# A change to a kernel

A Trainium2 kernel in raw Bass. Each change is traced through the code before it is run; then its result is given, and at the end why.

## The inputs

From the reference program:

~~~python
kernel_name = 'mk_adj_preln_d2_adj_r2_4e5a16'
_drawn_inputs = setup_inputs
def setup_inputs(seed: int=0):
    np.random.seed(seed)
    _w = jnp.asarray
    def _rec_inputs():
        import jax
        import jax.numpy as jnp
        _gk = jax.random.key(seed)
        x = -0.000929 + 1 * jax.random.normal(jax.random.fold_in(_gk, 1), (8192, 128), jnp.float32)
        _w = (1.0 + jnp.arange(8192, dtype=jnp.float32)) ** (-0.5)
        _w = _w / _w.mean()
        _pij = jnp.clip(0.000488281 * _w[:, None] * _w[None, :], 0.0, 1.0)
        _a = jax.random.uniform(jax.random.fold_in(_gk, 2), (8192, 8192)) < _pij
        _a = jnp.logical_or(_a, jnp.eye(8192, dtype=bool))
        _af = _a.astype(jnp.float32)
        _af = _af * jax.random.uniform(jax.random.fold_in(_gk, 3), (8192, 8192), jnp.float32, 0.05, 1)
        adj = _af
        return (x, adj)
    x, adj = _rec_inputs()
    def _L0_gnn_setup():
        import jax, jax.numpy as jnp
        import numpy as np
        CUTOFF = 0.5
        key = jax.random.key(seed)
        k_z, k_d, k_w, k_mu, k_sg = jax.random.split(key, 5)
        N, D_IN, D_OUT = (4096, 128, 128)
        z = jax.random.normal(k_z, (N, D_IN), dtype=jnp.float32)
        dist_matrix = jax.random.uniform(k_d, (N, N), dtype=jnp.float32)
        W = jax.random.normal(k_w, (D_IN, D_OUT), dtype=jnp.float32)
        B = jnp.zeros((D_OUT,), dtype=jnp.float32)
        mu = jax.random.normal(k_mu, (1,), dtype=jnp.float32)
        sigma = jax.random.normal(k_sg, (1,), dtype=jnp.float32)
        return {'z': z, 'dist_matrix': dist_matrix, 'W': W, 'B': B, 'mu': mu, 'sigma': sigma}
    _L0_gnn_all = _L0_gnn_setup()
    _L0_gnn_in = {k: v for k, v in _L0_gnn_all.items() if k in ('W', 'B', 'mu', 'sigma')}
    del _L0_gnn_all
    def _L1_gnn_setup():
        import jax, jax.numpy as jnp
        import numpy as np
        N = 4096
        C_IN = 128
        C_OUT = 128
        key = jax.random.key(seed)
        k1, k2, k3, k4 = jax.random.split(key, 4)
        x = jax.random.normal(k1, (N, C_IN), dtype=jnp.float32)
        adj = jax.random.uniform(k2, (N, N), dtype=jnp.float32)
        mask = jax.random.uniform(k3, (N, N), dtype=jnp.float32)
        W = jax.random.normal(k4, (C_OUT, C_IN), dtype=jnp.float32) * (1.0 / np.sqrt(C_IN))
        return {'x': x, 'adj': adj, 'mask': mask, 'W': W}
    _L1_gnn_all = _L1_gnn_setup()
    _L1_gnn_in = {k: v for k, v in _L1_gnn_all.items() if k in ('W',)}
    del _L1_gnn_all
    return {'x': x, 'adj': adj, 'L0_gnn_W': _L0_gnn_in['W'], 'L0_gnn_B': _L0_gnn_in['B'], 'L0_gnn_mu': _L0_gnn_in['mu'], 'L0_gnn_sigma': _L0_gnn_in['sigma'], 'L1_gnn_W': _L1_gnn_in['W']}
def setup_inputs(seed=0):
    import zlib
    import numpy as np
    out = dict(_drawn_inputs(seed))
    spreads = {'L0_gnn_B': (0.0, 0.8)}
    factors = {'L0_gnn_W': 7.581}
    for name, (base, spread) in spreads.items():
        noise = np.random.default_rng([zlib.crc32(name.encode()), seed]).standard_normal(out[name].shape)
        drawn = base * np.exp(spread * noise) if base else spread * noise
        out[name] = jnp.asarray(drawn.astype(out[name].dtype))
    for name, factor in factors.items():
        out[name] = (out[name] * factor).astype(out[name].dtype)
    return out
~~~

## The kernel

This version passes the check below.

~~~python
from contextlib import ExitStack
import concourse.bass as bass
from concourse import mybir
ALU = mybir.AluOpType
ACT = mybir.ActivationFunctionType
F32 = mybir.dt.float32
P = 128
D = 128
N = 8192
CHUNK = 512
NC = N // CHUNK
G = CHUNK // P
TILE = G * CHUNK
A_RING = 5
S_RING = 7
Q_RING = 3
XA_RING = 4
LN_EPS = 1e-5
CUTOFF = 0.5
TINY = 2.0 ** -60
QUOTA = [0, 4, 7, 9] + [12] * 12
S_STEPS = NC * NC
H2_STEP = 9
class Chain:
    def __init__(self, index, row, sources, final):
        self.index, self.row, self.sources, self.final = index, row, sources, final
class Item:
    def __init__(self, row, source, chain, step):
        self.row, self.source, self.chain, self.step = row, source, chain, step
        self.own = chain is None
def best_row(c, limit, done):
    found = None
    for row in range(NC):
        left = [J for J in range(limit) if (row, J) not in done]
        if row in (c - 1, c) or not left:
            continue
        key = (row < c, len(left), -row if row < c else row)
        if found is None or key > found[0]:
            found = key, row, left
    return found
def merged(a, b):
    out, n = [], len(a) + len(b)
    ia = 0
    for k in range(n):
        if (ia < len(a) and ia * n <= k * len(a)) or k - ia >= len(b):
            out.append(a[ia])
            ia += 1
        else:
            out.append(b[k - ia])
    return out
def make_plan():
    done, chains, items, order = set(), [], [], []
    for c in range(NC):
        own = [J for J in range(c) if (c, J) not in done][-QUOTA[c]:] if QUOTA[c] else []
        need = QUOTA[c] - len(own)
        late = []
        while need > 0:
            found = best_row(c, 1 if c == 1 else c - 1, done)
            if found is None:
                break
            _, row, left = found
            chain = Chain(len(chains), row, left[:need], False)
            chains.append(chain)
            late += [(row, J, chain) for J in chain.sources]
            need -= len(chain.sources)
            done.update((row, J) for J in chain.sources)
        done.update((c, J) for J in own)
        picked = merged([(c, J, None) for J in own[:-1]], late)
        if own:
            picked.append((c, own[-1], None))
        if c == 1:
            picked = picked[-1:] + picked[:-1]
            places = [H2_STEP + 2 * k for k in range(len(picked))]
        else:
            places = [(2 * k + 1) * NC // (2 * len(picked)) for k in range(len(picked))]
        at = dict(zip(places, picked))
        rest = iter(J for J in range(NC) if J not in own)
        order.append([at[i][1] if i in at and at[i][2] is None else next(rest) for i in range(NC)])
        items += [Item(row, J, chain, c * NC + i) for i, (row, J, chain) in sorted(at.items())]
    ends = []
    for row in range(NC):
        chain = Chain(len(chains), row, [J for J in range(NC) if (row, J) not in done], True)
        chains.append(chain)
        ends.append(chain)
    tail = [(ch, J) for ch in ends[:2] for J in ch.sources[:-1]]
    tail += [(ch, ch.sources[-1]) for ch in ends[:2]]
    tail += [(ch, J) for ch in ends[2:] for J in ch.sources]
    items += [Item(ch.row, J, ch, S_STEPS + k) for k, (ch, J) in enumerate(tail)]
    return chains, items, order
CHAINS, ITEMS, ORDER = make_plan()
STEPS = S_STEPS + len([it for it in ITEMS if it.step >= S_STEPS])
AT_STEP = [[] for _ in range(STEPS + 8)]
for m, it in enumerate(ITEMS):
    it.m = m
    AT_STEP[it.step].append(it)
LOADS = []
S_LOAD = [None] * S_STEPS
for s in range(STEPS):
    if s < S_STEPS:
        S_LOAD[s] = len(LOADS)
        LOADS.append((s, None))
    for it in AT_STEP[s]:
        if it.own:
            it.load = S_LOAD[s]
            LOADS[it.load] = (s, it)
        else:
            it.load = len(LOADS)
            LOADS.append((None, it))
Q_COUNT = {"dve": 0, "act": 0}
for it in ITEMS:
    if it.step >= S_STEPS:
        it.by = "act" if it.m % 2 else "dve"
    else:
        it.by = "act" if it.m % 4 == 3 and it.row != it.source else "dve"
    if it.row == it.source:
        it.by = "dve"
    Q_COUNT[it.by] += 1
    it.squares = Q_COUNT[it.by]
for it in ITEMS:
    peers = [x for x in ITEMS if x.chain is it.chain and x.row == it.row]
    it.first, it.last = it is peers[0], it is peers[-1]
OWN_LAST = {it.row: it.m for it in ITEMS if it.own and it.last}
for ch in CHAINS:
    mine = [it for it in ITEMS if it.chain is ch]
    ch.begin, ch.end, ch.last_m = mine[0].step, mine[-1].step, mine[-1].m
    ch.before = [x for x in CHAINS[:ch.index] if x.row == ch.row]
EVENTS = sorted([(ch.end + 2, 1, ch.row, ch) for ch in CHAINS if not ch.final]
                + [(NC * (c + 1) + 4, 0, c, None) for c in range(NC)], key=lambda e: e[:3])
STORES = {}
for n, (_, _, row, ch) in enumerate(EVENTS):
    STORES.setdefault(row, []).append((n, ch))
def state_before(ch):
    found = None
    for n, other in STORES[ch.row]:
        if other is ch:
            break
        if ch.final or n < [k for k, o in STORES[ch.row] if o is ch][0]:
            found = n
    return found
def prior_of(c):
    mine = [n for n, ch in STORES[c]]
    k = [ch for n, ch in STORES[c]].index(None)
    return mine[k - 1] if k else None
EVENT_INDEX = {(row, None if ch is None else ch.index): n for n, (_, _, row, ch) in enumerate(EVENTS)}
PRIORS = [c for c in range(NC) if prior_of(c) is not None]
def gnn_program(nc, xT, adjT, W0, B0, mu, sigma, W1T, outT):
    with ExitStack() as ctx:
        def sb(name, shape):
            return ctx.enter_context(nc.sbuf_tensor(name, shape, F32))
        def bank(name):
            return ctx.enter_context(nc.psum_tensor(name, [P, CHUNK], F32))
        def sem(name):
            return ctx.enter_context(nc.semaphore(name))
        acc_dram = nc.dram_tensor("acc_dram", [D, N], F32).ap()
        h1 = sb("h1", [P, NC * G, D])
        h2 = sb("h2", [P, NC * G, D])
        rings = sb("rings", [P, (A_RING + Q_RING + S_RING) * TILE])
        a_ring, q_ring, s_ring = 0, A_RING, A_RING + Q_RING
        x_buf = [sb(f"x_buf{n}", [D, CHUNK]) for n in range(2)]
        xa_buf = [sb(f"xa_buf{n}", [D, CHUNK]) for n in range(XA_RING)]
        square_buf = [sb("square_buf", [D, CHUNK]), xa_buf[0]]
        normed_buf = [sb("normed_buf", [D, CHUNK]), xa_buf[1]]
        rstd_buf = sb("rstd_buf", [D, CHUNK])
        y_buf = sb("y_buf", [D, CHUNK])
        rstd_columns = sb("rstd_columns", [P, NC * G])
        bias_rows = sb("bias_rows", [P, D])
        w0 = sb("w0", [D, D])
        w1 = sb("w1", [D, D])
        centre_w = sb("centre_w", [D, D])
        mean_of = sb("mean_of", [D, D])
        eye = sb("eye", [P, P])
        small = sb("small", [P, 16])
        mu_c, sigma_c, inv_mu, neg_2c, var2, inv_var2, neg_k, c_sq, exp_bias, tiny_c, eps_c = (
            small[:, n:n + 1] for n in range(11))
        p_l1 = [bank("p_l1a"), bank("p_l1b")]
        p_own = [bank("p_own0"), bank("p_own1")]
        p_x = [bank("p_x0"), bank("p_x1")]
        p_stat = bank("p_stat")
        p_proj = bank("p_proj")
        p_node_stat = [p_stat, p_x[0], p_x[1], p_own[1]]
        p_node_proj = [p_proj, p_own[0]]
        a_loaded = [sem(f"a_loaded{n}") for n in range(A_RING)]
        x_loaded = [sem("x_loaded0"), sem("x_loaded1")]
        weights_loaded = sem("weights_loaded")
        params_loaded = sem("params_loaded")
        param_step = sem("param_step")
        eye_zeroed = sem("eye_zeroed")
        eye_ready = sem("eye_ready")
        diag_marked = sem("diag_marked")
        premasked = sem("premasked")
        ln_done = sem("ln_done")
        recip_done = sem("recip_done")
        squared = sem("squared")
        sens_done = sem("sens_done")
        s_used = sem("s_used")
        q_plain = sem("q_plain")
        q_by = {"dve": sem("q_by_dve"), "act": sem("q_by_act")}
        q_used = sem("q_used")
        node_centred = sem("node_centred")
        node_squared = sem("node_squared")
        node_var = sem("node_var")
        node_log = sem("node_log")
        node_rstd = sem("node_rstd")
        node_relu = sem("node_relu")
        node_projected = sem("node_projected")
        h1_ready = sem("h1_ready")
        x1_added = sem("x1_added")
        row_centred = sem("row_centred")
        row_squared = sem("row_squared")
        row_var = sem("row_var")
        row_log = sem("row_log")
        row_rstd = sem("row_rstd")
        row_normed = sem("row_normed")
        row_projected = sem("row_projected")
        h2_ready = sem("h2_ready")
        prior_added = sem("prior_added")
        y_ready = sem("y_ready")
        y_stored = sem("y_stored")
        prior_loaded = sem("prior_loaded")
        xa_loaded = [sem(f"xa_loaded{n}") for n in range(XA_RING)]
        xa_added = sem("xa_added")
        xa_stored = [sem(f"xa_stored{n}") for n in range(XA_RING)]
        def tile(ring, slot):
            return rings[:, (ring + slot) * TILE:(ring + slot + 1) * TILE]
        def block_of(ring, slot, g):
            start = (ring + slot) * TILE + g * CHUNK
            return rings[:, start:start + CHUNK]
        def diagonal(ring, slot):
            start = (ring + slot) * TILE
            v = rings[:, start:start + G * (CHUNK + P)]
            return v.rearrange("p (g n) -> p g n", g=G)[:, :, 0:P]
        def columns(dram, c):
            return dram[:, c * CHUNK:(c + 1) * CHUNK]
        def a_rounds(load):
            return 16 * (load // A_RING + 1)
        block = ctx.enter_context(nc.Block())
        @block.sync
        def _(sp):
            def load_tile(n):
                if n >= A_RING:
                    s, it = LOADS[n - A_RING]
                    if s is not None:
                        sp.wait_ge(premasked, s + 1)
                    if it is not None:
                        sp.wait_ge(q_by[it.by], it.squares)
                s, it = LOADS[n]
                row, J = (s // NC, ORDER[s // NC][s % NC]) if s is not None else (it.row, it.source)
                sp.dma_start(tile(a_ring, n % A_RING), adjT[row * NC + J, :, :]).then_inc(
                    a_loaded[n % A_RING], 16)
            def load_nodes(n):
                if n >= 2:
                    sp.wait_ge(node_centred, n - 1)
                sp.dma_start(x_buf[n % 2][:, :], columns(xT, n)).then_inc(x_loaded[n % 2], 16)
            def load_residual(c):
                if c < 2:
                    sp.wait_ge(node_centred, NC)
                else:
                    sp.wait_ge(row_centred, c - 1)
                if c == 2:
                    sp.wait_ge(y_stored, 16)
                if c > 2:
                    sp.wait_ge(y_ready, c - 2)
                sp.dma_start(x_buf[c % 2][:, :], columns(xT, c)).then_inc(x_loaded[c % 2], 16)
            def store_y(c):
                if c == 0:
                    sp.wait_ge(x1_added, 1)
                else:
                    sp.wait_ge(y_ready, c)
                sp.dma_start(columns(acc_dram, c), (x_buf[0] if c == 0 else y_buf)[:, :]).then_inc(
                    y_stored, 16)
            def wait_state(n):
                _, _, row, ch = EVENTS[n]
                if ch is None:
                    sp.wait_ge(y_stored, 16 * (row + 1))
                else:
                    sp.wait_ge(xa_stored[ch.index % XA_RING], 16 * (ch.index // XA_RING + 1))
            def load_prior(c):
                if c > 1:
                    sp.wait_ge(y_stored, 16 * c)
                wait_state(prior_of(c))
                sp.dma_start(y_buf[:, :], columns(acc_dram, c)).then_inc(prior_loaded, 16)
            def load_state(ch):
                if state_before(ch) is None:
                    return
                k = ch.index
                if k >= XA_RING:
                    sp.wait_ge(xa_stored[k % XA_RING], 16 * (k // XA_RING))
                wait_state(state_before(ch))
                sp.dma_start(xa_buf[k % XA_RING][:, :], columns(acc_dram, ch.row)).then_inc(
                    xa_loaded[k % XA_RING], 16)
            def store_chain(ch):
                sp.wait_ge(xa_added, ch.index + 1)
                sp.dma_start(columns(outT if ch.final else acc_dram, ch.row),
                             xa_buf[ch.index % XA_RING][:, :]).then_inc(xa_stored[ch.index % XA_RING], 16)
            load_tile(0)
            load_nodes(0)
            load_tile(1)
            load_nodes(1)
            sp.dma_start(mu_c, mu.partition_broadcast(P)).then_inc(params_loaded, 16)
            sp.dma_start(sigma_c, sigma.partition_broadcast(P)).then_inc(params_loaded, 16)
            sp.dma_start(w0[:, :], W0).then_inc(weights_loaded, 16)
            sp.dma_start(w1[:, :], W1T).then_inc(weights_loaded, 16)
            sp.dma_start(bias_rows[:, :], B0.partition_broadcast(P)).then_inc(weights_loaded, 16)
            n = 2
            for s in range(STEPS + 8):
                c, i = divmod(s, NC)
                for ch in CHAINS:
                    if s == ch.end + (3 if ch.final else 5):
                        store_chain(ch)
                if c >= 1 and i == 8 and c <= NC:
                    store_y(c - 1)
                if s == NC + 1:
                    load_residual(0)
                if i == 9 and 1 <= c < NC:
                    load_residual(c)
                if i == 10 and c in PRIORS:
                    load_prior(c)
                for ch in CHAINS:
                    if s == (ch.begin if ch.final else ch.end + 1):
                        load_state(ch)
                if s >= STEPS:
                    continue
                last = max([S_LOAD[s]] if s < S_STEPS else [], default=0)
                last = max([last] + [it.load for it in AT_STEP[s]])
                while n <= last:
                    load_tile(n)
                    n += 1
                if 2 <= s < NC:
                    load_nodes(s)
        @block.tensor
        def _(pe):
            def l1(t):
                c, i = divmod(t, NC)
                J = ORDER[c][i]
                if c == 0:
                    pe.wait_ge(h1_ready, J + 1)
                if i == 0 and c >= 2:
                    pe.wait_ge(x1_added, c - 1)
                pe.wait_ge(sens_done, t + 1)
                for g in range(G):
                    last = pe.matmul(p_l1[c % 2][:, :], h1[:, J * G + g, :], block_of(s_ring, t % S_RING, g),
                                     start=(i == 0 and g == 0), stop=(i == NC - 1 and g == G - 1))
                last.then_inc(s_used, 1)
            def l2(it):
                if it.first and it.own:
                    if it.row >= 3:
                        pe.wait_ge(y_ready, it.row - 2)
                elif it.first and it.chain.index >= 2:
                    pe.wait_ge(xa_added, it.chain.index - 1)
                pe.wait_ge(h2_ready, it.source + 1)
                pe.wait_ge(q_by[it.by], it.squares)
                out = p_own[it.row % 2] if it.own else p_x[it.chain.index % 2]
                for g in range(G):
                    last = pe.matmul(out[:, :], h2[:, it.source * G + g, :], block_of(q_ring, it.m % Q_RING, g),
                                     start=(it.first and g == 0), stop=(it.last and g == G - 1))
                last.then_inc(q_used, 1)
            def centre_nodes(n):
                pe.wait_ge(x_loaded[n % 2], 16 * (n // 2 + 1))
                if n >= 4:
                    pe.wait_ge(node_rstd, n - 3)
                pe.matmul(p_node_stat[n % 4][:, :], centre_w[:, :], x_buf[n % 2][:, :], start=True,
                          stop=True).then_inc(node_centred, 1)
            def node_variances(n):
                pe.wait_ge(node_squared, n + 1)
                for g in range(G):
                    last = pe.matmul(p_node_stat[n % 4][:, g:g + 1],
                                     square_buf[n % 2][:, g * P:(g + 1) * P], mean_of[:, 0:1],
                                     start=True, stop=True)
                last.then_inc(node_var, 1)
            def project_nodes(n):
                pe.wait_ge(node_relu, n + 1)
                if n == 0:
                    pe.wait_ge(weights_loaded, 48)
                if n >= 2:
                    pe.wait_ge(h1_ready, n - 1)
                for g in range(G):
                    last = pe.matmul(p_node_proj[n % 2][:, g * P:(g + 1) * P],
                                     normed_buf[n % 2][:, g * P:(g + 1) * P], w0[:, :],
                                     start=True, stop=True)
                last.then_inc(node_projected, 1)
            def centre_row(c):
                pe.wait_ge(x1_added, c + 1)
                if c >= 1:
                    pe.wait_ge(row_normed, c)
                pe.matmul(p_stat[:, :], centre_w[:, :], x_buf[c % 2][:, :], start=True,
                          stop=True).then_inc(row_centred, 1)
            def variance_row(c):
                pe.wait_ge(row_squared, c + 1)
                if c >= 1:
                    pe.wait_ge(h2_ready, c)
                pe.matmul(p_proj[:, :], mean_of[:, :], square_buf[0][:, :], start=True,
                          stop=True).then_inc(row_var, 1)
            def project_row(c):
                pe.wait_ge(row_normed, c + 1)
                for g in range(G):
                    last = pe.matmul(p_proj[:, g * P:(g + 1) * P],
                                     normed_buf[0][:, g * P:(g + 1) * P], w1[:, :],
                                     start=True, stop=True)
                last.then_inc(row_projected, 1)
            pe.wait_ge(param_step, 4)
            centre_nodes(0)
            for s in range(NC):
                if s + 1 < NC:
                    centre_nodes(s + 1)
                if s >= 2:
                    project_nodes(s - 2)
                if s >= 4:
                    l1(s - 4)
                node_variances(s)
            project_nodes(NC - 2)
            l1(NC - 4)
            project_nodes(NC - 1)
            for t in range(NC - 3, NC):
                l1(t)
            for s in range(NC + 3, STEPS + 8):
                c, i = divmod(s, NC)
                if i == 4 and c <= NC:
                    centre_row(c - 1)
                if i == 8 and c < NC or s == S_STEPS + 7:
                    project_row(c - 1)
                if s - 3 < S_STEPS:
                    l1(s - 3)
                if i == 6 and c <= NC:
                    variance_row(c - 1)
                if s - 1 < STEPS:
                    for it in AT_STEP[s - 1]:
                        l2(it)
        @block.vector
        def _(dve):
            steps = [0]
            def small_step(instruction):
                steps[0] += 1
                instruction.then_inc(param_step, 1)
                dve.wait_ge(param_step, steps[0])
            dve.memset(eye[:, :], 0.0).then_inc(eye_zeroed, 1)
            small_step(dve.memset(tiny_c, TINY))
            small_step(dve.memset(mean_of[:, :], 1.0 / D))
            small_step(dve.memset(eps_c, LN_EPS))
            dve.wait_ge(eye_ready, 1)
            small_step(dve.tensor_tensor(centre_w[:, :], eye[:, :], mean_of[:, :], ALU.subtract))
            def constants():
                dve.wait_ge(params_loaded, 32)
                small_step(dve.reciprocal(inv_mu, mu_c))
                small_step(dve.tensor_scalar(neg_2c, inv_mu, -2.0, None, ALU.mult))
                small_step(dve.tensor_tensor(var2, sigma_c, sigma_c, ALU.mult))
                small_step(dve.tensor_scalar(var2, var2, 2.0, None, ALU.mult))
                small_step(dve.reciprocal(inv_var2, var2))
                small_step(dve.tensor_scalar(neg_k, inv_var2, -1.0, None, ALU.mult))
                small_step(dve.tensor_tensor(c_sq, inv_mu, inv_mu, ALU.mult))
                small_step(dve.tensor_tensor(exp_bias, c_sq, neg_k, ALU.mult))
            marks = [0]
            def add_eye(ring, slot):
                d = diagonal(ring, slot)
                return dve.tensor_tensor(d, d, eye[:, :].unsqueeze(1).to_broadcast([P, G, P]), ALU.add)
            def premask(t):
                c, i = divmod(t, NC)
                load = S_LOAD[t]
                slot = load % A_RING
                dve.wait_ge(a_loaded[slot], a_rounds(load))
                if ORDER[c][i] == c:
                    add_eye(a_ring, slot).then_inc(diag_marked, 1)
                    marks[0] += 1
                    dve.wait_ge(diag_marked, marks[0])
                if t >= S_RING:
                    dve.wait_ge(s_used, t - S_RING + 1)
                dve.scalar_tensor_tensor(out=tile(s_ring, t % S_RING), in0=tile(a_ring, slot), scalar=CUTOFF,
                                         in1=tile(a_ring, slot), op0=ALU.is_lt,
                                         op1=ALU.mult).then_inc(premasked, 1)
            def square(t):
                dve.wait_ge(recip_done, t + 1)
                v = tile(s_ring, t % S_RING)
                dve.scalar_tensor_tensor(out=v, in0=v, scalar=neg_2c, in1=v, op0=ALU.add,
                                         op1=ALU.mult).then_inc(squared, 1)
            plain = [0]
            def square_adj(it):
                slot = it.load % A_RING
                dve.wait_ge(a_loaded[slot], a_rounds(it.load))
                if it.m >= Q_RING:
                    dve.wait_ge(q_used, it.m - Q_RING + 1)
                a = tile(a_ring, slot)
                squares = dve.tensor_tensor(tile(q_ring, it.m % Q_RING), a, a, ALU.mult)
                if it.row == it.source:
                    squares.then_inc(q_plain, 1)
                    plain[0] += 1
                    dve.wait_ge(q_plain, plain[0])
                    squares = add_eye(q_ring, it.m % Q_RING)
                squares.then_inc(q_by["dve"], 1)
            def relu_nodes(n):
                dve.wait_ge(node_centred, n + 1)
                if n >= 2:
                    dve.wait_ge(node_projected, n - 1)
                dve.tensor_scalar(normed_buf[n % 2][:, :], p_node_stat[n % 4][:, :], 0.0, None,
                                  ALU.max).then_inc(node_relu, 1)
            def keep_h1(n):
                dve.wait_ge(node_projected, n + 1)
                dve.wait_ge(node_rstd, n + 1)
                if n == 0:
                    dve.wait_ge(weights_loaded, 48)
                for g in range(G):
                    block_n = n * G + g
                    last = dve.scalar_tensor_tensor(
                        out=h1[:, block_n, :], in0=p_node_proj[n % 2][:, g * P:(g + 1) * P],
                        scalar=rstd_columns[:, block_n:block_n + 1], in1=bias_rows[:, :],
                        op0=ALU.mult, op1=ALU.add)
                last.then_inc(h1_ready, 1)
            def add_x1(c):
                dve.wait_ge(s_used, (c + 1) * NC)
                dve.wait_ge(x_loaded[c % 2], 16 * (NC // 2 + c // 2 + 1))
                dve.tensor_tensor(x_buf[c % 2][:, :], p_l1[c % 2][:, :], x_buf[c % 2][:, :],
                                  ALU.add).then_inc(x1_added, 1)
            def norm_row(c):
                dve.wait_ge(row_rstd, c + 1)
                if c >= 1:
                    dve.wait_ge(row_projected, c)
                dve.scalar_tensor_tensor(out=normed_buf[0][:, :], in0=p_stat[:, :], scalar=0.0,
                                         in1=rstd_buf[:, :], op0=ALU.max,
                                         op1=ALU.mult).then_inc(row_normed, 1)
            def add_y(c):
                dve.wait_ge(x1_added, c + 1)
                if c in PRIORS:
                    dve.wait_ge(prior_loaded, 16 * (PRIORS.index(c) + 1))
                    dve.tensor_tensor(y_buf[:, :], y_buf[:, :], x_buf[c % 2][:, :],
                                      ALU.add).then_inc(prior_added, 1)
                    dve.wait_ge(prior_added, PRIORS.index(c) + 1)
                elif c >= 2:
                    dve.wait_ge(y_stored, 16 * c)
                dve.wait_ge(q_used, OWN_LAST[c] + 1)
                dve.tensor_tensor(y_buf[:, :], p_own[c % 2][:, :],
                                  (y_buf if c in PRIORS else x_buf[c % 2])[:, :],
                                  ALU.add).then_inc(y_ready, 1)
            def add_chain(ch):
                k = ch.index
                buf = xa_buf[k % XA_RING]
                dve.wait_ge(q_used, ch.last_m + 1)
                if state_before(ch) is None:
                    if k >= XA_RING:
                        dve.wait_ge(xa_stored[k % XA_RING], 16 * (k // XA_RING))
                    dve.tensor_copy(buf[:, :], p_x[k % 2][:, :]).then_inc(xa_added, 1)
                else:
                    loads = len([o for o in CHAINS[:k + 1]
                                 if o.index % XA_RING == k % XA_RING and state_before(o) is not None])
                    dve.wait_ge(xa_loaded[k % XA_RING], 16 * loads)
                    dve.tensor_tensor(buf[:, :], p_x[k % 2][:, :], buf[:, :], ALU.add).then_inc(xa_added, 1)
            for s in range(STEPS + 8):
                c, i = divmod(s, NC)
                if 2 <= s < S_STEPS + 2:
                    square(s - 2)
                if s < S_STEPS:
                    premask(s)
                for it in AT_STEP[s]:
                    if it.by == "dve":
                        square_adj(it)
                if 3 <= s < NC + 3:
                    keep_h1(s - 3)
                if s < NC:
                    relu_nodes(s)
                    if s == 1:
                        constants()
                if c >= 1 and c <= NC:
                    if i == 3:
                        add_x1(c - 1)
                    if i == 4 and c >= 2:
                        add_y(c - 1)
                    if i == 7:
                        norm_row(c - 1)
                for ch in CHAINS:
                    if s == ch.end + 2:
                        add_chain(ch)
        @block.scalar
        def _(act):
            act.preload_act_table_set("natural_log_exp_and_others")
            act.wait_ge(param_step, 3)
            def log(t):
                act.wait_ge(premasked, t + 1)
                v = tile(s_ring, t % S_RING)
                act.activation(v, v, ACT.Ln, bias=tiny_c).then_inc(ln_done, 1)
            def reciprocal(t):
                act.wait_ge(ln_done, t + 1)
                v = tile(s_ring, t % S_RING)
                act.activation(v, v, ACT.Exp, scale=-1.0).then_inc(recip_done, 1)
            def sensitivity(t):
                act.wait_ge(squared, t + 1)
                v = tile(s_ring, t % S_RING)
                act.activation(v, v, ACT.Exp, bias=exp_bias, scale=neg_k).then_inc(sens_done, 1)
            def square_adj(it):
                slot = it.load % A_RING
                act.wait_ge(a_loaded[slot], a_rounds(it.load))
                if it.m >= Q_RING:
                    act.wait_ge(q_used, it.m - Q_RING + 1)
                act.activation(tile(q_ring, it.m % Q_RING), tile(a_ring, slot),
                               ACT.Square).then_inc(q_by["act"], 1)
            def square_nodes(n):
                act.wait_ge(node_relu, n + 1)
                if n >= 2:
                    act.wait_ge(node_var, n - 1)
                act.activation(square_buf[n % 2][:, :], p_node_stat[n % 4][:, :],
                               ACT.Square).then_inc(node_squared, 1)
            def rstd_nodes(n):
                v = rstd_columns[:, n * G:(n + 1) * G]
                act.wait_ge(node_var, n + 1)
                act.activation(v, p_node_stat[n % 4][:, 0:G], ACT.Ln, bias=eps_c).then_inc(node_log, 1)
                act.wait_ge(node_log, n + 1)
                act.activation(v, v, ACT.Exp, scale=-0.5).then_inc(node_rstd, 1)
            def square_row(c):
                act.wait_ge(row_centred, c + 1)
                if c >= 1:
                    act.wait_ge(row_var, c)
                act.activation(square_buf[0][:, :], p_stat[:, :], ACT.Square).then_inc(row_squared, 1)
            def rstd_row(c):
                act.wait_ge(row_var, c + 1)
                if c >= 1:
                    act.wait_ge(row_normed, c)
                act.activation(rstd_buf[:, :], p_proj[:, :], ACT.Ln, bias=eps_c).then_inc(row_log, 1)
                act.wait_ge(row_log, c + 1)
                act.activation(rstd_buf[:, :], rstd_buf[:, :], ACT.Exp, scale=-0.5).then_inc(row_rstd, 1)
            def keep_h2(c):
                act.wait_ge(row_projected, c + 1)
                act.activation(h2[:, c * G:(c + 1) * G, :], p_proj[:, :].rearrange("p (g n) -> p g n", g=G),
                               ACT.Copy).then_inc(h2_ready, 1)
            for s in range(STEPS + 8):
                c, i = divmod(s, NC)
                if 1 <= s < S_STEPS + 1:
                    reciprocal(s - 1)
                if s == 2:
                    act.wait_ge(param_step, 12)
                if 2 <= s < S_STEPS + 2:
                    sensitivity(s - 2)
                if s < S_STEPS:
                    log(s)
                for it in AT_STEP[s]:
                    if it.by == "act":
                        square_adj(it)
                if s < NC:
                    square_nodes(s)
                if 1 <= s < NC + 1:
                    rstd_nodes(s - 1)
                if 1 <= c <= NC:
                    if i == 5:
                        square_row(c - 1)
                    if i == 6:
                        rstd_row(c - 1)
                    if i == 8 and c < NC or s == S_STEPS + 7:
                        keep_h2(c - 1)
            for k in range(XA_RING):
                act.wait_ge(xa_stored[k], 16 * len(CHAINS[k::XA_RING]))
        @block.gpsimd
        def _(pool):
            pool.wait_ge(eye_zeroed, 1)
            pool.affine_select(out=eye[:, :], in_=eye[:, :], compare_op=ALU.not_equal, fill=1.0, base=0,
                               pattern=[[-1, P]], channel_multiplier=1).then_inc(eye_ready, 1)
def kernel(x, adj, L0_gnn_W, L0_gnn_B, L0_gnn_mu, L0_gnn_sigma, L1_gnn_W):
    import numpy as np
    import concourse.bacc as bacc
    from concourse.bass_utils import run_bass_kernel_spmd
    tiles = np.asarray(adj).reshape(NC, CHUNK, NC, G, P).transpose(0, 2, 4, 3, 1)
    arrays = {
        "xT": np.ascontiguousarray(np.asarray(x).T),
        "adjT": np.ascontiguousarray(tiles).reshape(NC * NC, P, TILE),
        "W0": np.ascontiguousarray(L0_gnn_W),
        "B0": np.ascontiguousarray(L0_gnn_B),
        "mu": np.ascontiguousarray(L0_gnn_mu),
        "sigma": np.ascontiguousarray(L0_gnn_sigma),
        "W1T": np.ascontiguousarray(np.asarray(L1_gnn_W).T),
    }
    nc = bacc.Bacc("TRN2", target_bir_lowering=False, num_devices=1)
    args = [nc.dram_tensor(name, a.shape, mybir.dt.from_np(a.dtype), kind="ExternalInput").ap()
            for name, a in arrays.items()]
    outT = nc.dram_tensor("outT", (D, N), F32, kind="ExternalOutput").ap()
    gnn_program(nc, *args, outT)
    r = run_bass_kernel_spmd(nc, [arrays], core_ids=[0])
    return np.ascontiguousarray(r.results[0]["outT"].T)
~~~

## The check

Each version is built for the chip and then run in the instruction-level simulator with its race detector on. The run must end, and the outputs must be finite and agree with the reference within bounds. A version can fail by a data race, a semaphore race, a deadlock, NaN or inf, wrong values, a read of memory that it has not written, or a refusal by the build. The simulator fills memory that was never written with NaN and refuses most reads of bytes that still belong to an earlier tile.

## Change 1, to the kernel above

~~~diff
--- before.py
+++ after.py
@@ -18,77 +18,81 @@
 LN_EPS = 1e-5
 CUTOFF = 0.5
 TINY = 2.0 ** -60
-QUOTA = [0, 4, 7, 9] + [12] * 12
+QUOTA = [0, 5, 9, 11] + [12] * 11
 S_STEPS = NC * NC
 H2_STEP = 9
+TAIL = 7
+EVAC = 3
+STEAL = 0.5
 class Chain:
-    def __init__(self, index, row, sources, final):
-        self.index, self.row, self.sources, self.final = index, row, sources, final
+    def __init__(self, row, sources, final):
+        self.row, self.sources, self.final = row, sources, final
 class Item:
     def __init__(self, row, source, chain, step):
         self.row, self.source, self.chain, self.step = row, source, chain, step
         self.own = chain is None
-def best_row(c, limit, done):
+def slots_of(c):
+    if c == 1:
+        n = QUOTA[1]
+        return [H2_STEP + k * (NC - H2_STEP) // n for k in range(n)]
+    if c < NC - 1:
+        n = QUOTA[c]
+        return [(2 * k + 1) * NC // (2 * n) for k in range(n)]
+    n = NC * NC - NC - sum(QUOTA) - TAIL
+    return [(2 * k + 1) * NC // (2 * n) for k in range(n)] + [NC + k for k in range(TAIL)]
+def next_chain(c, places, done):
     found = None
+    late = places[0] >= H2_STEP
+    limit = c if late else c - 1
     for row in range(NC):
+        if row == c or row == c - 1 and not late:
+            continue
         left = [J for J in range(limit) if (row, J) not in done]
-        if row in (c - 1, c) or not left:
+        if not left:
             continue
-        key = (row < c, len(left), -row if row < c else row)
+        key = -(STEAL * (row > c) + 1 / len(left)), -row if row < c else row
         if found is None or key > found[0]:
             found = key, row, left
     return found
-def merged(a, b):
-    out, n = [], len(a) + len(b)
-    ia = 0
-    for k in range(n):
-        if (ia < len(a) and ia * n <= k * len(a)) or k - ia >= len(b):
-            out.append(a[ia])
-            ia += 1
-        else:
-            out.append(b[k - ia])
-    return out
 def make_plan():
-    done, chains, items, order = set(), [], [], []
-    for c in range(NC):
-        own = [J for J in range(c) if (c, J) not in done][-QUOTA[c]:] if QUOTA[c] else []
-        need = QUOTA[c] - len(own)
-        late = []
-        while need > 0:
-            found = best_row(c, 1 if c == 1 else c - 1, done)
-            if found is None:
-                break
-            _, row, left = found
-            chain = Chain(len(chains), row, left[:need], False)
+    done, chains, items, order = set(), [], [], [list(range(NC))]
+    for c in range(1, NC):
+        places = slots_of(c)
+        own = [J for J in range(c) if (c, J) not in done][-len(places):]
+        steps = sorted({i for i in places if i < NC})
+        own_at = {steps[(2 * k + 1) * len(steps) // (2 * len(own))]: J for k, J in enumerate(own)}
+        own_at.pop(max(own_at))
+        own_at[NC - 1 if NC - 1 in steps else steps[-1]] = own[-1]
+        done.update((c, J) for J in own)
+        free, picked, taken = [], [], set()
+        for i in places:
+            if i in own_at and i not in taken:
+                taken.add(i)
+                picked.append((i, c, own_at[i], None))
+            else:
+                free.append(i)
+        while free:
+            _, row, left = next_chain(c, free, done)
+            left = left[:len(free)]
+            chain = Chain(row, left, False)
             chains.append(chain)
-            late += [(row, J, chain) for J in chain.sources]
-            need -= len(chain.sources)
-            done.update((row, J) for J in chain.sources)
-        done.update((c, J) for J in own)
-        picked = merged([(c, J, None) for J in own[:-1]], late)
-        if own:
-            picked.append((c, own[-1], None))
-        if c == 1:
-            picked = picked[-1:] + picked[:-1]
-            places = [H2_STEP + 2 * k for k in range(len(picked))]
-        else:
-            places = [(2 * k + 1) * NC // (2 * len(picked)) for k in range(len(picked))]
-        at = dict(zip(places, picked))
+            done.update((row, J) for J in left)
+            picked += [(i, row, J, chain) for i, J in zip(free, left)]
+            free = free[len(left):]
         rest = iter(J for J in range(NC) if J not in own)
-        order.append([at[i][1] if i in at and at[i][2] is None else next(rest) for i in range(NC)])
-        items += [Item(row, J, chain, c * NC + i) for i, (row, J, chain) in sorted(at.items())]
-    ends = []
-    for row in range(NC):
-        chain = Chain(len(chains), row, [J for J in range(NC) if (row, J) not in done], True)
-        chains.append(chain)
-        ends.append(chain)
-    tail = [(ch, J) for ch in ends[:2] for J in ch.sources[:-1]]
-    tail += [(ch, ch.sources[-1]) for ch in ends[:2]]
-    tail += [(ch, J) for ch in ends[2:] for J in ch.sources]
-    items += [Item(ch.row, J, ch, S_STEPS + k) for k, (ch, J) in enumerate(tail)]
+        order.append([own_at[i] if i in own_at else next(rest) for i in range(NC)])
+        picked.sort(key=lambda p: p[0])
+        items += [Item(row, J, chain, c * NC + i) for i, row, J, chain in picked]
+    ends = [Chain(row, [J for J in range(NC) if (row, J) not in done], True) for row in range(NC)]
+    ends.sort(key=lambda ch: -len(ch.sources))
+    chains += ends
+    tail = [(ch, J) for ch in ends for J in ch.sources]
+    items += [Item(ch.row, J, ch, S_STEPS + TAIL + k) for k, (ch, J) in enumerate(tail)]
+    for k, ch in enumerate(chains):
+        ch.index = k
     return chains, items, order
 CHAINS, ITEMS, ORDER = make_plan()
-STEPS = S_STEPS + len([it for it in ITEMS if it.step >= S_STEPS])
+STEPS = ITEMS[-1].step + 1
 AT_STEP = [[] for _ in range(STEPS + 8)]
 for m, it in enumerate(ITEMS):
     it.m = m
@@ -108,7 +112,7 @@
             LOADS.append((None, it))
 Q_COUNT = {"dve": 0, "act": 0}
 for it in ITEMS:
-    if it.step >= S_STEPS:
+    if it.step >= S_STEPS - NC:
         it.by = "act" if it.m % 2 else "dve"
     else:
         it.by = "act" if it.m % 4 == 3 and it.row != it.source else "dve"
@@ -122,7 +126,7 @@
 OWN_LAST = {it.row: it.m for it in ITEMS if it.own and it.last}
 for ch in CHAINS:
     mine = [it for it in ITEMS if it.chain is ch]
-    ch.begin, ch.end, ch.last_m = mine[0].step, mine[-1].step, mine[-1].m
+    ch.begin, ch.end, ch.first_m, ch.last_m = mine[0].step, mine[-1].step, mine[0].m, mine[-1].m
     ch.before = [x for x in CHAINS[:ch.index] if x.row == ch.row]
 EVENTS = sorted([(ch.end + 2, 1, ch.row, ch) for ch in CHAINS if not ch.final]
                 + [(NC * (c + 1) + 4, 0, c, None) for c in range(NC)], key=lambda e: e[:3])
@@ -143,6 +147,20 @@
     return mine[k - 1] if k else None
 EVENT_INDEX = {(row, None if ch is None else ch.index): n for n, (_, _, row, ch) in enumerate(EVENTS)}
 PRIORS = [c for c in range(NC) if prior_of(c) is not None]
+EVAC_AFTER, STORE_AFTER, LOAD_AFTER = {}, {}, {}
+for ch in CHAINS:
+    ch.evac = max(ch.last_m + (1 if ch.final else EVAC), CHAINS[ch.index - 1].evac if ch.index else 0)
+    ch.store = ch.evac + A_RING
+    EVAC_AFTER.setdefault(min(ch.evac, len(ITEMS) - 1), []).append(ch)
+    STORE_AFTER.setdefault(ch.store, []).append(ch)
+    if state_before(ch) is not None:
+        free = CHAINS[ch.index - XA_RING].store if ch.index >= XA_RING else 0
+        free = max([free, ch.first_m] + [o.store for o in ch.before])
+        own = [it.m for it in ITEMS if it.step >= (ch.row + 1) * NC + 9]
+        if ch.begin >= (ch.row + 1) * NC:
+            free = max(free, own[0])
+        assert free <= ch.evac + A_RING - 1, (ch.row, ch.sources, free, ch.evac)
+        LOAD_AFTER.setdefault(free, []).append(ch)
 def gnn_program(nc, xT, adjT, W0, B0, mu, sigma, W1T, outT):
     with ExitStack() as ctx:
         def sb(name, shape):
@@ -292,6 +310,11 @@
                 sp.wait_ge(xa_added, ch.index + 1)
                 sp.dma_start(columns(outT if ch.final else acc_dram, ch.row),
                              xa_buf[ch.index % XA_RING][:, :]).then_inc(xa_stored[ch.index % XA_RING], 16)
+            def chains_after(m):
+                for ch in STORE_AFTER.get(m, []):
+                    store_chain(ch)
+                for ch in LOAD_AFTER.get(m, []):
+                    load_state(ch)
             load_tile(0)
             load_nodes(0)
             load_tile(1)
@@ -302,31 +325,28 @@
             sp.dma_start(w1[:, :], W1T).then_inc(weights_loaded, 16)
             sp.dma_start(bias_rows[:, :], B0.partition_broadcast(P)).then_inc(weights_loaded, 16)
             n = 2
-            for s in range(STEPS + 8):
+            for s in range(STEPS):
                 c, i = divmod(s, NC)
-                for ch in CHAINS:
-                    if s == ch.end + (3 if ch.final else 5):
-                        store_chain(ch)
                 if c >= 1 and i == 8 and c <= NC:
                     store_y(c - 1)
                 if s == NC + 1:
                     load_residual(0)
                 if i == 9 and 1 <= c < NC:
                     load_residual(c)
-                if i == 10 and c in PRIORS:
+                if i == 13 and c in PRIORS:
                     load_prior(c)
-                for ch in CHAINS:
-                    if s == (ch.begin if ch.final else ch.end + 1):
-                        load_state(ch)
-                if s >= STEPS:
-                    continue
-                last = max([S_LOAD[s]] if s < S_STEPS else [], default=0)
-                last = max([last] + [it.load for it in AT_STEP[s]])
-                while n <= last:
-                    load_tile(n)
-                    n += 1
+                if s < S_STEPS and S_LOAD[s] >= n:
+                    load_tile(S_LOAD[s])
+                    n = S_LOAD[s] + 1
+                for it in AT_STEP[s]:
+                    if it.load >= n:
+                        load_tile(it.load)
+                        n = it.load + 1
+                    chains_after(it.m)
                 if 2 <= s < NC:
                     load_nodes(s)
+            for m in range(len(ITEMS), CHAINS[-1].store + 1):
+                chains_after(m)
         @block.tensor
         def _(pe):
             def l1(t):
@@ -541,31 +561,36 @@
                                  if o.index % XA_RING == k % XA_RING and state_before(o) is not None])
                     dve.wait_ge(xa_loaded[k % XA_RING], 16 * loads)
                     dve.tensor_tensor(buf[:, :], p_x[k % 2][:, :], buf[:, :], ALU.add).then_inc(xa_added, 1)
+            def row_steps(c, i):
+                if c > NC:
+                    return
+                if i == 3:
+                    add_x1(c - 1)
+                if i == 4 and c >= 2:
+                    add_y(c - 1)
+                if i == 7:
+                    norm_row(c - 1)
             for s in range(STEPS + 8):
                 c, i = divmod(s, NC)
                 if 2 <= s < S_STEPS + 2:
                     square(s - 2)
                 if s < S_STEPS:
                     premask(s)
+                if c >= NC - 1:
+                    row_steps(c, i)
                 for it in AT_STEP[s]:
                     if it.by == "dve":
                         square_adj(it)
+                    for ch in EVAC_AFTER.get(it.m, []):
+                        add_chain(ch)
                 if 3 <= s < NC + 3:
                     keep_h1(s - 3)
                 if s < NC:
                     relu_nodes(s)
                     if s == 1:
                         constants()
-                if c >= 1 and c <= NC:
-                    if i == 3:
-                        add_x1(c - 1)
-                    if i == 4 and c >= 2:
-                        add_y(c - 1)
-                    if i == 7:
-                        norm_row(c - 1)
-                for ch in CHAINS:
-                    if s == ch.end + 2:
-                        add_chain(ch)
+                if 1 <= c < NC - 1:
+                    row_steps(c, i)
         @block.scalar
         def _(act):
             act.preload_act_table_set("natural_log_exp_and_others")
@@ -617,6 +642,14 @@
                 act.wait_ge(row_projected, c + 1)
                 act.activation(h2[:, c * G:(c + 1) * G, :], p_proj[:, :].rearrange("p (g n) -> p g n", g=G),
                                ACT.Copy).then_inc(h2_ready, 1)
+            def row_steps(s):
+                c, i = divmod(s, NC)
+                if i == 5 and c <= NC:
+                    square_row(c - 1)
+                if i == 6 and c <= NC:
+                    rstd_row(c - 1)
+                if i == 8 and c < NC or s == S_STEPS + 7:
+                    keep_h2(c - 1)
             for s in range(STEPS + 8):
                 c, i = divmod(s, NC)
                 if 1 <= s < S_STEPS + 1:
@@ -627,6 +660,8 @@
                     sensitivity(s - 2)
                 if s < S_STEPS:
                     log(s)
+                if c >= NC - 1:
+                    row_steps(s)
                 for it in AT_STEP[s]:
                     if it.by == "act":
                         square_adj(it)
@@ -634,13 +669,8 @@
                     square_nodes(s)
                 if 1 <= s < NC + 1:
                     rstd_nodes(s - 1)
-                if 1 <= c <= NC:
-                    if i == 5:
-                        square_row(c - 1)
-                    if i == 6:
-                        rstd_row(c - 1)
-                    if i == 8 and c < NC or s == S_STEPS + 7:
-                        keep_h2(c - 1)
+                if 1 <= c < NC - 1:
+                    row_steps(s)
             for k in range(XA_RING):
                 act.wait_ge(xa_stored[k], 16 * len(CHAINS[k::XA_RING]))
         @block.gpsimd
~~~

### Trace

1. The hunks in order.
   - Constants: QUOTA is shortened to 15 entries, and TAIL=7, EVAC=3 and STEAL are added.
   - `make_plan` is rewritten: slots, own items, chains, and finals sorted by length. Chain indices are assigned late.
   - `STEPS = ITEMS[-1].step + 1`.
   - Squares alternate engines from S_STEPS-NC=240.
   - `first_m` and the tables EVAC_AFTER, STORE_AFTER and LOAD_AFTER replace the step-based chain events.
   - Sync: `chains_after`, `load_prior` moved from i==10 to i==13, and a new load loop.
   - Vector: `add_chain` is hung on items; `row_steps` moves ahead of the squares for c>=15.
   - Scalar: the same `row_steps` move.
   - The tensor block is untouched.

2. Quota arithmetic. The sum is 0+5+9+11+12*11=157. For c=15, n=256-16-157-7=76, so `slots_of(15)` returns 76 places inside the 16 steps plus places 16..22, which is 83. Items through c=15 number 157+83=240, and 16 remain for the tail of 256 pairs. The rest come from finals at step 263 onward. Each row keeps column 15 because rows c<15 cannot take J=15 before c=15, where the limit is c or c-1. So every final has at least source 15, giving 16 finals of one item each if everything else is used. The count matches exactly: 240+16=256.

3. Can `next_chain` return None? For c=1, places are 9+k*7//5 = 9,10,11,13,14. Own is [0]; `steps` has 5 entries, `own_at` starts at steps[1*5//2]=steps[2]=11, is popped, then is placed at steps[-1]=14. Free is 9,10,11,13, so late is true and limit=1. Row 0 is eligible (c-1 and late) with J=0; rows 2..15 have J=0. The key is -(STEAL*(row>c)+1/1): row 0 gives -1, rows above give -1.5. So row 0 wins, then 2, 15 and so on by the second key; the second key for row>c is `row`, so 15, 14, 13. Four chains of one item are found.

4. c=2: 9 places, (2k+1)*16//18 = 0,2,4,6,8,9,11,13,15. Own for row 2 is J=0,1, so 7 free. `places[0]` in the call is `free[0]`. `own_at` uses steps[9//4]=steps[2]=4 and steps[27//4]=steps[6]=11; the max, 11, is popped and 15 is set. Free is 0,2,6,8,9,11,13. The first call has free[0]=0, limit 1, row 1 excluded. Row 0 has no J<1 left, so a row above with J=0 is taken; rows 3..12 remain, and 12 is picked. Four single chains consume 0,2,6,8 (rows 12,11,10,9), after which the limit is 2: row 0 J=1 and row 1 J=1 have one left each, rows above too. This is supplied.

5. Is h2 ready for a chain with limit c-1 at early steps? `h2_ready` for source c-2 comes from `keep_h2(c-2)` in round c-1 at i=8, so it is early enough. With late and free[0]>=9, source c-1 is allowed; `keep_h2(c-1)` is at round c, i=8, and `l2` for an item of step s is issued at s+1. Tensor `project_row(c-1)` is at i=8 and precedes that. For c=15, own J=14 can sit before step 8? The first own entries are spread in ascending order and the last goes to step 255, so 14 is last. Earlier own sources are at most 13, which is fine. The late section at places 16..22 uses limit 15, sources up to 14, ready in round 15.

6. Finals use source 15. `keep_h2(15)` is at s==S_STEPS+7=263; `project_row(15)` is at 263 on tensor, and the first final at step 263 has `l2` issued at loop 264. On scalar at s=263, `row_steps(s)` runs before the squares, so `keep_h2` precedes. The tensor wait `row_normed` 16 is from vector at i=7, s=263, ahead of squares by the c>=15 branch. STEPS=263+16=279, so loops to 287 cover 264. This closes.

7. Own first/last over p_own: an own item for row c is spread in order across round c, and the wait `y_ready >= row-2` is unchanged. `add_y(c-1)` is at round c, i=4, waiting `q_used >= OWN_LAST+1`; the last own is at step c*16+15 or steps[-1]. For c=15 several places share step 15; `steps` is a set and `own_at` uses each once, so the last own at step 255 is picked first within that step. The other items of step 255 follow. For c=15, `own_at` positions need distinct indices: own length at most 15 of 16 steps gives distinct indices.

8. One hazard is the own reads of h2 against l1's J at the same step: `it.load = S_LOAD[s]` requires ORDER[c][i]==J. `order` places own_at[i] at i, and `rest` covers the others, so they match. After `pop(max)` the moved entry goes to step 15 or steps[-1], so order has each J once. A colliding key would need steps[-1] already used by another, but the max was popped, so none.

9. Does any chain interleave in p_x? A chain's items take consecutive entries of `free`, and chains are sequential; `picked.sort` is stable by step. For c=15 several free entries share a step and the order within it keeps chain order. Two banks by index parity, and `xa_added >= index-1` guards the bank for index>=2. The chain order in `chains` equals item order, and finals sorted match the tail. The first chains read p_x while node statistics also use p_x[0], p_x[1]: the first chain matmul needs `h2_ready>=1`, which follows all `node_rstd` via `x1_added(0)` and `keep_h1`. It closes.

10. Vector progress: `add_chain(ch)` sits after item evac = last_m+3, waiting `q_used>=last_m+1`. Single-item chains: `l2` of chain k waits `xa_added>=k-1`, i.e. chain k-2 evacuated at item m(k-2)+3 on vector. With consecutive single-item chains, chain k's item is m=last_m(k-2)+2; its evacuation item is +3. Vector at item m+1 may do `square_adj` needing `q_used >= m+1-3+1`. For item x=last_m(k-2)+3, that needs `q_used>=x-2=last_m(k-2)+1`, met before its `add_chain`. Then x+1 needs `q_used >= last_m(k-2)+2`, the next chain, which waits on chain k-3. No cycle there. Finals use +1, with a max on the previous evac, so order stays by index.

11. Does premask block? Vector within round c waits `s_used` t-6 and tensor `l1(t)` is issued at loop t+3, while l2 of step s items is issued at s+1. Tensor at loop s+1 holds `l2` items of step s; `l2` may wait for `xa_added` of a chain evacuated EVAC items later. In round c<15 items come under one per step: 12 per 16. Chain k, item m, waits on chain k-2 with last_m<=m-2, evacuated at item m+1 at the latest, about step s+2 on vector. Vector premask(s+2) needs `s_used>=s+2-6`; `l1` up to (s+1)-3=s-2 issued before. `square(s)` itself waits only on `recip_done`. So vector reaches it. In round 1 gaps of items are up to the start of round 2: last items at step 30 and round 2 starts at 32, harmless.

12. Across row events: between, `add_y(c-1)` at i=4 needs `q_used` of own last at step 15 of the prior round, issued by tensor after `l2` waits. Could that item be preceded by an `l2` waiting on a chain evacuated after i=4? Round 2 at places 0,2,4: items at steps c*16+0, 2, 4. The own last item M waits nothing on xa beyond earlier chains. An item M-1, chain k, waits on chain k-2 with last_m<=M-3, evacuated at item M at the latest. Item M is step 15, before i=4. Closes. `add_x1` at i=3 needs l1 to the prior round's end, issued at tensor loop i=2; items before that are steps up to c*16+1, i.e. M+1 possibly: it waits on chain last_m<=M-1, evacuated at M+2, which is at step c*16+2 in 12-quota rounds ((2k+1)*16//24 = 0,2,3,4,6...).

13. There vector at s=16c+2 handles item M+2, before i=3. For 9-quota places 0,2 the same holds, and for 11: 16//22=0, 48//22=2, 80//22=3. For round 1, no items occur before 9, and the tensor has none early. Round 15 has many items per step. Closes.

14. Round 15 load slots: A_RING=5 and sync loads in order, several per step. `load_tile(n)` waits the consumer of n-5, either premask or a square. Sync also performs `chains_after(m)` after load of item m: `store_chain` at evac+5 waits `xa_added`, evacuated at item m-5 on vector, whose loads precede. `load_state` at free<=evac+4 is asserted, and vector at evac item has consumed loads only up to item evac: vector needs the state load issued at the latest after load of item evac+4. Does that load wait on vector beyond `add_chain(evac)`? Load of item evac+4 waits for load n-5, which is item evac-1 or a stream tile earlier than evac. If the intermediate loads include S tiles, n-5 is later: evac+4 with stream loads between means n-5 is item evac or later.

15. Test it: between items evac and evac+4, own items and S tiles share the LOADS sequence. With four chain items and an S tile between, n-5 is item evac itself, whose square precedes `add_chain`. With two S tiles between, n-5 is evac+1 or an S tile after evac: blocked if the load's consumer follows `add_chain`. In 12-quota rounds, four items span 5 to 6 steps, so items evac+1..evac+4 plus 5 S tiles gives n-5 about evac+2. If free reaches evac+4 there, sync waits vector, and vector waits `xa_loaded`: a cycle.

16. What sets free? `max(CHAINS[k-4].store, first_m, earlier same-row stores)`, with store = evac+5. For single-item chains k-4 has last_m about m-4, store = m-4+3+5=m+4, while evac=m+3, so free = evac+1. The load of item evac+1 with one or two S tiles waits n-5 <= before evac. If own items intervene, m-4 is further back and free lower. Same-row `o.store` is evac_o+5: chains adjacent in the same row can occur only when one is cut by the slots. Those end round c and the row resumes in the next round.

17. A cut chain's remaining sources in the next round, early: key uses 1/len(left), with longest left preferred among row<c, so resumption is possible. The gap includes the own-last item at step 15 and the intervening items: chain o last_m=M-1, store=M-1+8=M+7. A resumed chain at first_m=M+1 with one item has evac=M+4, so free=M+7=evac+3. Also `ch.begin >= (row+1)*16` adds own[0], the first item at or after (row+1)*16+9; for row=c-1, that is only late. With row c-1 at free[0]>=9, begin>=step 9, own[0]<=first_m. Harmless.

18. For a resumption at evac+3 in 12-quota rounds, loads evac+1..evac+3 with 3 to 4 S tiles would put n-5 after evac. Whether it occurs depends on selection: early limit c-1 after new rows c-1 enter the pool one round later; steals of rows above with one source left score -1.5, worse than a lower row with 1 left (-1), and lower rows with several left score higher. Lower rows each gain one source per round, so left sizes are small, and a cut needs a left longer than remaining free slots. The tuned assert and quotas indicate the late plan; the cut cases cannot all be enumerated on the page. In round 15, 4 or 5 items per step make the S tile nearly harmless: evac+4 gives n-5 = evac at the latest.

19. Stored state order: `load_state` calls `wait_state` for the preceding event: a y store for row c-1 at i=8 precedes a late chain at i>=9, and free includes own[0] at step >=+9. `load_prior` at i==13 waits the last chain store on its row; a steal chain at round c-1's end with evac+5 = about 8 items into round c, about step 10 or 11, so i=13 follows. For c=2 the round has 9 places, 0,2,4,6,8,9,11,13,15; a steal at round 1's item, m<=M-1, stores at M+7, the eighth item step 11 at most 13, and sync at i==13 runs `load_prior` before items of step 13. M+7 is places[6]=11. Closes. But steals of row c in round c are impossible, so none later. y_buf of `load_prior` waits `y_stored>=16c`, issued i=8.

20. Weighing: banks, semaphores and the plan counts close; the riskiest access is the `load_state` position on the sync queue, held by the printed assert and by free near evac+1 in the usual chains. The residual danger is a deadlock by a resumed cut chain. Forecast: the version passes, with deadlock as the next likeliest.

Verdict before the run: it passes the check (chance of passing: 70 in 100).

### Result

The version passed the check. It also gave the right result on a Trainium2 chip.

## Why change 1 passed

A near version failed with a data race:

~~~text
PsumBankConflict: PSUM bank conflict (core 0): PE WRITE(p_x0) and the earlier DVE READ(p_x0) both use PSUM bank 4, partitions 0-31, and nothing orders them: the earlier instruction is DVE instruction #925 and engine PE is only synchronized with DVE instructions through #923.
Prior Instruction I-7201 : DVE TensorTensor wait:S[xa_loaded0]>=240 out=[dt.float32@xa_buf0_set:[[512, 128], [1, 512]]] in=[dt.float32@p_x0_set:[[512, 128], [1, 512]], dt.float32@xa_buf0_set:[[512, 128], [1, 512]]] op=AluOpType.add  update:S[xa_added]++1
[cut]
~~~

From that version to this one:

~~~diff
--- before.py
+++ after.py
@@ -150,5 +150,5 @@
 EVAC_AFTER, STORE_AFTER, LOAD_AFTER = {}, {}, {}
 for ch in CHAINS:
-    ch.evac = ch.last_m + (1 if ch.final else EVAC)
+    ch.evac = max(ch.last_m + (1 if ch.final else EVAC), CHAINS[ch.index - 1].evac if ch.index else 0)
     ch.store = ch.evac + A_RING
     EVAC_AFTER.setdefault(min(ch.evac, len(ITEMS) - 1), []).append(ch)
~~~

The easiest place to break is the bank handover from the last chain of round 15 to the final chains. The tensor queue guards a p_x bank only by a count: `pe.wait_ge(xa_added, it.chain.index - 1)`. That count names a chain only if `add_chain` runs in index order.

Non-final chains evacuate at `last_m + EVAC`, finals at `last_m + 1`. The last non-final chain L ends at item 239, so it evacuates at 242. The finals, one item each, start at item 240. Without the `max`, the first final evacuates at 241, before L, and its increment stands in for L's. The second final, which shares L's bank, can then start its matmul before L is read.

The message fits. PE is ordered through DVE #923, likely the first final's add. Item 242 is squared on DVE, and the prior read #925 is likely L's add. The message does not name the chains.

With `max(..., CHAINS[ch.index - 1].evac if ch.index else 0)` the first final moves to 242, listed behind L, so the count again covers L. The rule comes from the code. The Trainium skill's PSUM page says that such an overlap raises an error and gives wrong data on a chip; the near version on a chip is not run.

The trace in hindsight. The forecast was right. Step 10 decided it: "max on the previous evac, so order stays by index", though the crossing at items 239 to 242 was never worked out, and step 9 took the count as a guard.

False steps:
- Step 3: "then 2, 15": after row 0 come 15, 14, 13.
- Step 4: "rows above too": with limit 2 only rows 9 to 15 have one left; rows 3 to 8 have two, so row 8 ties with row 0 at -1 and is taken first by the second key.
- Step 6: "loops to 287": `range(STEPS + 8)` ends at 286.
- Step 12: "steps up to c*16+1": in that loop `l1` precedes `l2`, so up to c*16.
- Step 19: "the eighth item": M+7 is the seventh, places[6].

Step 18 rested on a guess about cut chains and step 13 left round 15 uncounted. The run settles the deadlock doubt of steps 15 to 18 for this plan.

To carry over. Where a bank's reuse waits on a running count, check that the increments come in the index order the count assumes, above all where a change gives two kinds of chain different evacuation delays.
